# Splitting the second half's final FFN residual add across VectorE, ScalarE and GpSimd, and reordering ScalarE's early attention work

A Trainium2 kernel in raw Bass, reviewed for correctness before it was run.

## The reference

~~~python
import numpy as np
import jax
import jax.numpy as jnp
def _softmax(x, axis=-1):
    return jax.nn.softmax(x, axis=axis)
def _gelu(x):
    return jax.nn.gelu(x, approximate=True)
def _silu(x):
    return jax.nn.silu(x)
def _sigmoid(x):
    return jax.nn.sigmoid(x)
def _layernorm(x, axis=-1, eps=1e-05):
    m = jnp.mean(x, axis=axis, keepdims=True)
    v = jnp.var(x, axis=axis, keepdims=True)
    return (x - m) / jnp.sqrt(v + eps)
def _scatter_add(tgt, idx, src, axis=0):
    return tgt.at[idx].add(src)
def _segment_sum(src, seg, n):
    return jax.ops.segment_sum(src, seg, n)
kernel_name = 'mk_seq_preln_d2_jaxref_r8_e689bf'
def setup_inputs(seed: int=0):
    np.random.seed(seed)
    _w = jnp.asarray
    def _L0_attn_setup():
        import jax, jax.numpy as jnp
        import numpy as np
        E = 256
        H = 3
        key = jax.random.key(seed)
        ks = jax.random.split(key, 6)
        B, N = (4, 256)
        x = jax.random.normal(ks[0], (B, N, E), dtype=jnp.float32)
        Wq = jax.random.normal(ks[1], (H, E, E), dtype=jnp.float32) * 0.02
        Wk = jax.random.normal(ks[2], (H, E, E), dtype=jnp.float32) * 0.02
        Wv = jax.random.normal(ks[3], (H, E, E), dtype=jnp.float32) * 0.02
        fc_w = jax.random.normal(ks[4], (E, E), dtype=jnp.float32) * 0.02
        fc_b = jax.random.normal(ks[5], (E,), dtype=jnp.float32) * 0.02
        return {'x': x, 'Wq': Wq, 'Wk': Wk, 'Wv': Wv, 'fc_w': fc_w, 'fc_b': fc_b}
    _L0_attn_in = _L0_attn_setup()
    def _L0_ffn_setup():
        import jax, jax.numpy as jnp
        import numpy as np
        D_MODEL = 256
        D_EXPERT = 1024
        EPS = 1e-08
        def ternary_quant(w):
            scale = jnp.mean(jnp.abs(w)) + EPS
            q = jnp.clip(jnp.round(w / scale), -1.0, 1.0) * scale
            return w + jax.lax.stop_gradient(q - w)
        key = jax.random.key(seed)
        k_x, k_up, k_gate, k_down = jax.random.split(key, 4)
        std_in = 1.0 / np.sqrt(D_MODEL)
        std_exp = 1.0 / np.sqrt(D_EXPERT)
        return {'x': jax.random.normal(k_x, (4, 256, D_MODEL), dtype=jnp.float32), 'W_up': jax.random.normal(k_up, (D_EXPERT, D_MODEL), dtype=jnp.float32) * std_in, 'W_gate': jax.random.normal(k_gate, (D_EXPERT, D_MODEL), dtype=jnp.float32) * std_in, 'W_down': jax.random.normal(k_down, (D_MODEL, D_EXPERT), dtype=jnp.float32) * std_exp}
    _L0_ffn_in = _L0_ffn_setup()
    def _L1_attn_setup():
        import jax, jax.numpy as jnp
        import numpy as np
        BATCH, SEQ, D_MODEL, N_HEADS, D_HEAD = (2, 256, 256, 16, 128)
        ATTN_SCALE = np.sqrt(D_HEAD).astype(np.float32)
        IGNORE = jnp.float32(-100000.0)
        key = jax.random.key(seed)
        ks = jax.random.split(key, 5)
        init = 1.0 / np.sqrt(D_MODEL)
        return {'x': jax.random.normal(ks[0], (BATCH, SEQ, D_MODEL), jnp.float32), 'W_Q': jax.random.normal(ks[1], (N_HEADS, D_MODEL, D_HEAD), jnp.float32) * init, 'W_K': jax.random.normal(ks[2], (N_HEADS, D_MODEL, D_HEAD), jnp.float32) * init, 'W_V': jax.random.normal(ks[3], (N_HEADS, D_MODEL, D_HEAD), jnp.float32) * init, 'W_O': jax.random.normal(ks[4], (N_HEADS, D_HEAD, D_MODEL), jnp.float32) * init, 'b_Q': jnp.zeros((N_HEADS, D_HEAD), jnp.float32), 'b_K': jnp.zeros((N_HEADS, D_HEAD), jnp.float32), 'b_V': jnp.zeros((N_HEADS, D_HEAD), jnp.float32), 'b_O': jnp.zeros((D_MODEL,), jnp.float32)}
    _L1_attn_in = _L1_attn_setup()
    def _L1_ffn_setup():
        import jax, jax.numpy as jnp
        import numpy as np
        QMAX = 127.0
        QMIN = -128.0
        key = jax.random.key(seed)
        k1, k2, k3 = jax.random.split(key, 3)
        B, N, D, O = (4, 512, 256, 256)
        x = jax.random.normal(k1, (B, N, D), dtype=jnp.float32)
        weight = jax.random.normal(k2, (O, D), dtype=jnp.float32)
        bias = jax.random.normal(k3, (O,), dtype=jnp.float32)
        return {'x': x, 'weight': weight, 'bias': bias}
    _L1_ffn_in = _L1_ffn_setup()
    _d = {'L0_attn_x': _L0_attn_in['x'], 'L0_attn_Wq': _L0_attn_in['Wq'], 'L0_attn_Wk': _L0_attn_in['Wk'], 'L0_attn_Wv': _L0_attn_in['Wv'], 'L0_attn_fc_w': _L0_attn_in['fc_w'], 'L0_attn_fc_b': _L0_attn_in['fc_b'], 'L0_ffn_W_up': _L0_ffn_in['W_up'], 'L0_ffn_W_gate': _L0_ffn_in['W_gate'], 'L0_ffn_W_down': _L0_ffn_in['W_down'], 'L1_attn_W_Q': _L1_attn_in['W_Q'], 'L1_attn_W_K': _L1_attn_in['W_K'], 'L1_attn_W_V': _L1_attn_in['W_V'], 'L1_attn_W_O': _L1_attn_in['W_O'], 'L1_attn_b_Q': _L1_attn_in['b_Q'], 'L1_attn_b_K': _L1_attn_in['b_K'], 'L1_attn_b_V': _L1_attn_in['b_V'], 'L1_attn_b_O': _L1_attn_in['b_O'], 'L1_ffn_weight': _L1_ffn_in['weight'], 'L1_ffn_bias': _L1_ffn_in['bias']}
    _x0 = _d['L0_attn_x']
    _d['L0_attn_x'] = jax.random.normal(jax.random.fold_in(jax.random.key(seed), 1), (2, 512, 256), dtype=_x0.dtype)
    del _x0
    return _d
def reference(L0_attn_x, L0_attn_Wq, L0_attn_Wk, L0_attn_Wv, L0_attn_fc_w, L0_attn_fc_b, L0_ffn_W_up, L0_ffn_W_gate, L0_ffn_W_down, L1_attn_W_Q, L1_attn_W_K, L1_attn_W_V, L1_attn_W_O, L1_attn_b_Q, L1_attn_b_K, L1_attn_b_V, L1_attn_b_O, L1_ffn_weight, L1_ffn_bias):
    def _L0_attn_ref(x, Wq, Wk, Wv, fc_w, fc_b):
        import jax, jax.numpy as jnp
        import numpy as np
        E = 256
        H = 3
        Q = jnp.einsum('bne,hde->hbnd', x, Wq)
        K = jnp.einsum('bne,hde->hbnd', x, Wk)
        V = jnp.einsum('bne,hde->hbnd', x, Wv)
        scale = 1.0 / jnp.sqrt(jnp.float32(E))
        scores = jnp.einsum('hbnd,hbmd->hbnm', Q, K) * scale
        w = jax.nn.softmax(scores, axis=2)
        attn = jnp.einsum('hbnm,hbmd->hbnd', w, V)
        mean = jnp.mean(attn, axis=0)
        return mean @ fc_w.T + fc_b
    def _L0_ffn_ref(x, W_up, W_gate, W_down):
        import jax, jax.numpy as jnp
        import numpy as np
        D_MODEL = 256
        D_EXPERT = 1024
        EPS = 1e-08
        def ternary_quant(w):
            scale = jnp.mean(jnp.abs(w)) + EPS
            q = jnp.clip(jnp.round(w / scale), -1.0, 1.0) * scale
            return w + jax.lax.stop_gradient(q - w)
        wu = ternary_quant(W_up)
        wg = ternary_quant(W_gate)
        wd = ternary_quant(W_down)
        up = jnp.einsum('bsd,ed->bse', x, wu)
        gate = jnp.einsum('bsd,ed->bse', x, wg)
        hidden = jax.nn.silu(up) * gate
        return jnp.einsum('bse,de->bsd', hidden, wd)
    def _L1_attn_ref(x, W_Q, W_K, W_V, W_O, b_Q, b_K, b_V, b_O):
        import jax, jax.numpy as jnp
        import numpy as np
        BATCH, SEQ, D_MODEL, N_HEADS, D_HEAD = (2, 256, 256, 16, 128)
        ATTN_SCALE = np.sqrt(D_HEAD).astype(np.float32)
        IGNORE = jnp.float32(-100000.0)
        q = jnp.einsum('bpd,hde->bphe', x, W_Q) + b_Q
        k = jnp.einsum('bpd,hde->bphe', x, W_K) + b_K
        v = jnp.einsum('bpd,hde->bphe', x, W_V) + b_V
        scores = jnp.einsum('bqhe,bkhe->bhqk', q, k) / ATTN_SCALE
        S = x.shape[1]
        causal = jnp.tril(jnp.ones((S, S), bool))
        scores = jnp.where(causal, scores, IGNORE)
        attn = jax.nn.softmax(scores, axis=-1)
        z = jnp.einsum('bkhe,bhqk->bqhe', v, attn)
        out = jnp.einsum('bqhe,hed->bqd', z, W_O) + b_O
        return out
    def _L1_ffn_ref(x, weight, bias):
        import jax, jax.numpy as jnp
        import numpy as np
        QMAX = 127.0
        QMIN = -128.0
        w_max = jnp.clip(jnp.max(jnp.abs(weight), axis=1, keepdims=True), 1e-08, None)
        w_scale = w_max / QMAX
        w_q = jnp.clip(jnp.round(weight / w_scale), QMIN, QMAX).astype(jnp.int8)
        w_scale = w_scale.squeeze(1).astype(jnp.float32)
        x_max = jnp.max(jnp.abs(x), axis=2, keepdims=True)
        x_scale = jnp.maximum(x_max / QMAX, 1e-12)
        x_q = jnp.clip(jnp.round(x / x_scale), QMIN, QMAX).astype(jnp.int8)
        acc = jnp.einsum('bnd,od->bno', x_q.astype(jnp.int32), w_q.astype(jnp.int32))
        y = acc.astype(jnp.float32) * x_scale.astype(jnp.float32) * w_scale[None, None, :]
        y = y + bias
        return y.astype(x.dtype)
    x = L0_attn_x
    x = x + _L0_attn_ref(_layernorm(x, axis=-1), L0_attn_Wq, L0_attn_Wk, L0_attn_Wv, L0_attn_fc_w, L0_attn_fc_b)
    x = x + _L0_ffn_ref(_layernorm(x, axis=-1), L0_ffn_W_up, L0_ffn_W_gate, L0_ffn_W_down)
    x = x + _L1_attn_ref(_layernorm(x, axis=-1), L1_attn_W_Q, L1_attn_W_K, L1_attn_W_V, L1_attn_W_O, L1_attn_b_Q, L1_attn_b_K, L1_attn_b_V, L1_attn_b_O)
    x = x + _L1_ffn_ref(_layernorm(x, axis=-1), L1_ffn_weight, L1_ffn_bias)
    return x
_drawn_inputs = setup_inputs
def setup_inputs(seed=0):
    import zlib
    import numpy as np
    out = dict(_drawn_inputs(seed))
    spreads = {'L1_attn_b_Q': (0.0, 0.328),
     'L1_attn_b_K': (0.0, 2.0),
     'L1_attn_b_V': (0.0, 0.1),
     'L1_attn_b_O': (0.0, 0.1)}
    factors = {'L0_attn_Wq': 8.0,
     'L0_attn_Wk': 8.0,
     'L0_attn_Wv': 6.303,
     'L0_attn_fc_w': 6.435,
     'L0_attn_fc_b': 3.244}
    for name, (base, spread) in spreads.items():
        noise = np.random.default_rng([zlib.crc32(name.encode()), seed]).standard_normal(out[name].shape)
        drawn = base * np.exp(spread * noise) if base else spread * noise
        out[name] = jnp.asarray(drawn.astype(out[name].dtype))
    for name, factor in factors.items():
        out[name] = (out[name] * factor).astype(out[name].dtype)
    return out
~~~

## The kernel before

This version passed the check below.

Parts that the change does not touch are left out, as marked.

~~~python
from contextlib import ExitStack
import concourse.bass as bass
from concourse import mybir
F32 = mybir.dt.float32
F32R = mybir.dt.float32r
BF16 = mybir.dt.bfloat16
ALU = mybir.AluOpType
ACT = mybir.ActivationFunctionType
AX = mybir.AxisListType
RADD = bass.bass_isa.ReduceOp.add
P = 128
D = 256
KD = D // P
HALVES = 2
SEQ = 512
CT = SEQ // P
TILES = HALVES * CT
EPS = 1e-5
H0 = 3
WARM = 8
DE = 1024
ECH = DE // P
FFN_STEPS = HALVES * ECH
QUAD = P // CT
V_GROUPS = 3
MOVED = 10
STORES = 16 * 2
LOADS = 16 * CT
H1 = 16
DH = 128
PAIRS = H1 // 2
WINDOWS = 2 * H1
QSCALE = float(1.0 / (DH ** 0.5))
MASKED = 1e30
HIGHEST = 3.0e38
W_COLS = KD * 2 * DH
PACK = 4 * W_COLS
BIASES = 6
QMAX = 127.0
QMIN = -128.0
ROUND = 1.5 * 2.0 ** 23
def build(nc, x, wq0, wk0, wv0, fcT, fcb, wupT, wgateT, wdownT, pack1, bias_all, bo1, qw, qb, out):
    ctx = ExitStack()
    with ctx:
        def sb(name, shape, dt=F32, where=ctx):
            return where.enter_context(nc.sbuf_tensor(name, shape, dt))
        def sem(name):
            return ctx.enter_context(nc.semaphore(name))
        X = sb("X", [P, TILES, D])
        XN = sb("XN", [P, CT, D])
# ... lines 51 to 111 left out
        BT = [sb(f"BT{i}", [P, MOVED, P], F32, memb) for i in range(2)]
        MV = [sb(f"MV{i}", [P, MOVED, P], F32, memb) for i in range(2)]
# ... lines 114 to 117 left out
        XQT = sb("XQT", [P, TILES, KD, P], BF16)
        OUT = sb("OUT", [P, TILES, D])
# ... lines 120 to 125 left out
        SM = sb("SM", [P, 2, SEQ])
        PR = sb("PR", [P, CT, SEQ])
# ... lines 128 to 130 left out
        SIL = sb("SIL", [P, 3, SEQ], F32, memf)
        HID = sb("HID", [P, 3, SEQ], F32, memf)
# ... lines 133 to 135 left out
        Z_hi = [sb(f"Z_hi{i}", [P, 2, SEQ], F32R) for i in range(2)]
        Z_lo = [sb(f"Z_lo{i}", [P, 2, SEQ], F32R) for i in range(2)]
        nmax1 = sb("nmax1", [P, CT])
        sum1 = sb("sum1", [P, CT])
        rec1 = sb("rec1", [P, CT])
        xam = sb("xam", [P, TILES])
        xs = sb("xs", [P, TILES])
        xinv = sb("xinv", [P, TILES])
        W_hi = [W_hi0, sb("W_hi1", [P, 3, KD, 2 * DH], F32R)]
        W_lo = [W_lo0, sb("W_lo1", [P, 3, KD, 2 * DH], F32R)]
        WO_hi = [WO_hi0, sb("WO_hi1", [P, 2, D], F32R)]
        WO_lo = [WO_lo0, sb("WO_lo1", [P, 2, D], F32R)]
        turned_dram = nc.dram_tensor("turned_dram", (2, P, MOVED, P), F32, kind="Internal").ap()
        bank = [ctx.enter_context(nc.psum_tensor(f"bank{i}", [P, 512], F32)) for i in range(8)]
        ld_x = [sem(f"ld_x{b}") for b in range(HALVES)]
        ld_qk0 = [sem(f"ld_qk0_{h}") for h in range(H0)]
        ld_v0 = [sem(f"ld_v0_{h}") for h in range(H0)]
        ld_fc, ld_bias, ld_qw = sem("ld_fc"), sem("ld_bias"), sem("ld_qw")
        warm_set = sem("warm_set")
        ld_w = [sem(f"ld_w{i}") for i in range(3)]
        ld_pack = [sem(f"ld_pack{i}") for i in range(4)]
        st_out = sem("st_out")
        table_set = sem("table_set")
        pool_step, consts, masks = sem("pool_step"), sem("consts"), sem("masks")
        ln_stats, ln_aggr, ln_var = sem("ln_stats"), sem("ln_aggr"), sem("ln_var")
        ln_rstd, ln_norm = sem("ln_rstd"), sem("ln_norm")
        xt_psum, xt_hi, xt_lo = sem("xt_psum"), sem("xt_hi"), sem("xt_lo")
        x_biased, x_added = sem("x_biased"), sem("x_added")
        qw_step, qw_diag = sem("qw_step"), sem("qw_diag")
        qw_psum, qw_done = sem("qw_psum"), sem("qw_done")
        pj0_psum, pj0_hi, pj0_done = sem("pj0_psum"), sem("pj0_hi"), sem("pj0_done")
        s0_psum, s0_max, s0_exp = sem("s0_psum"), sem("s0_max"), sem("s0_exp")
        e0_hi, e0_lo, r0 = sem("e0_hi"), sem("e0_lo"), sem("r0")
        o0_psum = sem("o0_psum")
        t_abs, t_sum, t_step, t_neg, t_ready = (sem(n) for n in ("t_abs", "t_sum", "t_step", "t_neg", "t_ready"))
        up_psum, gate_psum, silu_done, prod_done = (sem(n) for n in ("up_psum", "gate_psum", "silu_done", "prod_done"))
        hid_hi, hid_lo, down_done = sem("hid_hi"), sem("hid_lo"), sem("down_done")
        wa_hi, wa_dve, wa_pool = sem("wa_hi"), sem("wa_dve"), sem("wa_pool")
        wb_dve, wb_pool, bias_ready = sem("wb_dve"), sem("wb_pool"), sem("bias_ready")
        ld_bias1 = sem("ld_bias1")
        pj_psum, pj_hi, pj_lo = sem("pj_psum"), sem("pj_hi"), sem("pj_lo")
        s_psum, s_max, s_exp, s_rec, p_norm = (sem(n) for n in ("s_psum", "s_max", "s_exp", "s_rec", "p_norm"))
        t_psum, pt_hi, t_free = sem("t_psum"), sem("pt_hi"), sem("t_free")
        bt_done = sem("bt_done")
        stored = [sem(f"stored{i}") for i in range(2)]
        moved = [sem(f"moved{i}") for i in range(2)]
        mv_hi, mv_lo = sem("mv_hi"), sem("mv_lo")
        z_psum, z_hi, z_free = sem("z_psum"), sem("z_hi"), sem("z_free")
        o_psum, o_free = sem("o_psum"), sem("o_free")
        q_absmax, q_scale, q_inv, q_clip, q_round = (
            sem(n) for n in ("q_absmax", "q_scale", "q_inv", "q_clip", "q_round"))
        q_ready, qt_psum, qt_done, y_psum = (sem(n) for n in ("q_ready", "qt_psum", "qt_done", "y_psum"))
        y_scaled, y_weighted = sem("y_scaled"), sem("y_weighted")
        y_product = sem("y_product")
        y_done = sem("y_done")
        block = ctx.enter_context(nc.Block())
        def steps(text):
            return [(step[0], int(step[1])) for step in text.split()]
        FIRST_MOVED, LAST_MOVED = 0, WINDOWS - 7
        STEADY_PE = (steps("S0 Q0 S1 O0 S2 K1 S3 V2 B0"),
                     steps("S0 Q0 S1 O0 S2 K1 S3 V2 B0"))
        STEADY_ACT = (steps("S0 C3 C2 Q0 S1 C1 C0 S2 K1 S3 V2 B0"),
                      steps("S0 C3 C2 Q0 S1 C1 C0 S2 K1 S3 V2 B0"))
        STEADY_DVE = (steps("S0 Z0 U2 U3 W2 S1 Q0 S2 O0 G0 G1 G2 G3 R0 S3 K1 U0 U1 R1"),
                      steps("S0 Z0 U2 U3 W2 S1 G0 Q0 S2 O0 G1 G3 R0 S3 K1 G2 U0 U1 R1"))
        EVEN_PE = steps("T0 T1 S0 O0 T2 T3 S1 Q0 S2 O1 K1 A0 S3 V2")
        EVEN_ACT = steps("T0 T1 W2 S0 T2 T3 S1 Q0 S2 K1 A0 S3")
        EVEN_DVE = steps("T0 T1 S0 W2 O0 T2 T3 S1 Q0 S2 O1 R0 K1 S3 A0 R1")
        ODD_PE = steps("T0 T1 S0 Q0 T2 T3 S1 S2 K1 A0 S3 V2")
        ODD_ACT = steps("T0 T1 W2 S0 Q0 T2 T3 S1 S2 K1 A0 S3")
        PE_ORDER = {w: STEADY_PE[w % 2] for w in range(1, LAST_MOVED + 1)} | {
            0: steps("S0 S1 Q0 S2 K1 S3 V2"),
            WINDOWS - 6: steps("T0 T1 S0 O0 S1 T2 T3 Q0 S2 K1 B0 S3 V2 A0"),
            WINDOWS - 5: EVEN_PE,
            WINDOWS - 4: EVEN_PE,
            WINDOWS - 3: ODD_PE,
            WINDOWS - 2: steps("T0 T1 S0 S1 O0 S2 T2 T3 S3 O1"),
            WINDOWS - 1: steps("T0 T1 B0 T2 A0 T3 O0 A1 O1 I0 I1")}
        ACT_ORDER = {w: STEADY_ACT[w % 2] for w in range(1, LAST_MOVED + 1)} | {
            1: steps("S0 S1 Q0 S2 K1 C3 C2 C1 C0 S3 V2 B0"),
            0: steps("W2 S0 S1 Q0 S2 K1 S3 V2"),
            WINDOWS - 6: steps("T0 T1 S0 C3 C2 C1 C0 S1 T2 Q0 S2 T3 K1 B0 S3 A0"),
            WINDOWS - 5: EVEN_ACT,
            WINDOWS - 4: EVEN_ACT,
            WINDOWS - 3: ODD_ACT,
            WINDOWS - 2: steps("T0 T1 S0 S1 T2 S2 T3 W2 S3"),
            WINDOWS - 1: steps("T0 T1 B0 T2 A0 T3 A1 X0 I0 I1")}
        DVE_ORDER = {w: STEADY_DVE[w % 2] for w in range(1, LAST_MOVED)} | {
            1: steps("S0 Z0 U2 U3 W2 S1 G0 Q0 S2 O0 G1 G3 R0 S3 K1 G2 U0 U1 R1"),
            0: steps("U2 U3 S0 W2 S1 Q0 S2 R0 S3 K1 U0 U1 R1"),
            LAST_MOVED: steps("S0 Z0 U2 U3 W2 S1 G0 Q0 S2 O0 G1 G3 R0 S3 K1 G2 R1"),
            WINDOWS - 6: steps("S0 Z0 W2 T0 T1 O0 S1 G3 T2 Q0 S2 T3 R0 K1 B0 S3 R1 A0"),
            WINDOWS - 5: EVEN_DVE,
            WINDOWS - 4: steps("T0 T1 S0 W2 O0 T2 T3 S1 L0 Q0 S2 O1 L1 R0 K1 S3 A0 R1 L2"),
            WINDOWS - 3: steps("T0 T1 S0 W2 N0 Q0 T2 T3 S1 N1 S2 R0 K1 N2 S3 A0 R1 N3"),
            WINDOWS - 2: steps("T0 T1 S0 S1 X0 S2 T2 R0 T3 W2 S3 O0 R1 X1 X2 O1"),
            WINDOWS - 1: steps("T0 T1 B0 T2 A0 T3 X3 O0")}
        ORDERS = {"pe": PE_ORDER, "act": ACT_ORDER, "dve": DVE_ORDER}
        HALF_OF = [b for _ in range(PAIRS - 2) for b in range(HALVES)] + [0, 0, 1, 1]
        PAIR_OF = [p for p in range(PAIRS - 2) for _ in range(HALVES)] + [PAIRS - 2, PAIRS - 1] * 2
        FIRST_GROUP = [PAIR_OF.index(p) for p in range(PAIRS)]
        def place(w):
            return PAIR_OF[w // 2], HALF_OF[w // 2], w % 2
        def loads_v(w):
            return w % 2 == 0 and w // 2 + 1 in FIRST_GROUP[1:]
        def loads_k(w):
            return w % 2 == 1 and (w + 3) // 2 in FIRST_GROUP[1:]
# ... lines 243 to 267 left out
        LN_BANKS = {0: (0, 1), 1: (0, 1), 2: (0, 1), 3: (0, 1), 4: (0, 1), 5: (6, 7)}
        GF_USES = 2 * H0
# ... lines 270 to 275 left out
        QUANTISED = ((0, CT), (CT, CT + 2), (CT + 2, TILES))
        Y_BANKS = (1, 0, 1, 0, 2, 1, 3, 0)
# ... lines 278 to 280 left out
        GROUPS = ((0, CT), (CT, CT + 2), (CT + 2, TILES))
# ... lines 282 to 291 left out
        def _(sp):
# ... lines 293 to 296 left out
            for h in range(H0):
                sp.dma_start(Wv_sb[:, KD * h:KD * (h + 1), :],
                             wv0[h].rearrange("(k p) e -> p k e", p=P)).then_inc(ld_v0[h], 16)
            sp.dma_start(X[:, CT:TILES, :], x[1].rearrange("(c p) d -> p c d", p=P)).then_inc(ld_x[1], 16)
            for dst, row in ((fcb_bc, fcb), (bo_bc, bo1), (qb_bc, qb)):
                sp.dma_start(dst[:], row.rearrange("(a d) -> a d", a=1).to_broadcast([P, D])).then_inc(ld_bias, 16)
# ... lines 303 to 347 left out
            for ready, count, t0, t1 in stores:
                sp.wait_ge(ready, count)
                rows = slice(t0 % CT * P, (t0 % CT + t1 - t0) * P)
                sp.dma_start(out[t0 // CT, rows, :].rearrange("(c p) d -> p c d", p=P),
                             OUT[:, t0:t1, :]).then_inc(st_out, 16)
            sp.wait_ge(st_out, 16 * len(stores))
        @block.tensor
        def _(pe):
# ... lines 356 to 446 left out
            for s in range(steps0):
# ... lines 448 to 457 left out
                if s == H0:
                    pe.wait_ge(x_added, CT)
                    int8_weights()
                if s + 1 < steps0:
# ... lines 462 to 483 left out
            def down(q):
                b, e = divmod(q, ECH)
                pe.wait_ge(hid_lo, q + 1)
                if e == 0:
                    pe.wait_ge(x_added, CT * (HALVES + b))
                for c in range(CT):
                    dst = bank[6 + c // 2][:, (c % 2) * D:(c % 2 + 1) * D]
                    pe.matmul(dst, HID_hi[:, q % 3, c * P:(c + 1) * P], T_down[:, e, :],
                              start=(e == 0 and c % 2 == 0), stop=False, skip_group_check=True)
                    mm = pe.matmul(dst, HID_lo[:, q % 3, c * P:(c + 1) * P], T_down[:, e, :],
                                   start=False, stop=(e == ECH - 1), skip_group_check=True)
                mm.then_inc(down_done, 1)
            pe.wait_ge(t_ready, 3)
            for q in range(FFN_STEPS):
# ... lines 498 to 502 left out
                if q == FFN_STEPS - 3:
                    layernorm_turn(4)
            def project_qk(w, which):
                p, b, h = place(w)
                if 3 * w + which >= 2:
                    pe.wait_ge(pj_lo, 3 * w + which - 1)
                for k in range(KD):
                    cols = slice(h * DH, (h + 1) * DH)
# ... lines 511 to 641 left out
            project_v(0)
            pe.wait_ge(silu_done, FFN_STEPS)
            scores(0, 0)
            scores(0, 1)
# ... lines 646 to 657 left out
        def _(act):
# ... lines 659 to 679 left out
            for s in range(HALVES * H0):
# ... lines 681 to 690 left out
                def v_hi(m):
# ... lines 692 to 694 left out
                    act.activation(V0_hi[:, m, :], pj0_bank(use)[:, 0:D], ACT.Copy,
                                   scale=rec0[:, m:m + 1]).then_inc(pj0_hi, 1)
                exp0(0)
                if s == 0:
# ... lines 699 to 718 left out
            def silu(q):
                act.wait_ge(up_psum, q + 1)
                if q >= 3:
                    act.wait_ge(prod_done, q - 2)
                act.activation(SIL[:, q % 3, :], bank[2 + q % 2][:], ACT.Silu, scale=tscale[:, 0:1]).then_inc(silu_done, 1)
            def hidden_hi(q):
                act.wait_ge(prod_done, q + 1)
                if q >= 3:
                    act.wait_ge(down_done, q - 2)
                act.copy(HID_hi[:, q % 3, :], HID[:, q % 3, :]).then_inc(hid_hi, 1)
            act.wait_ge(consts, 1)
# ... lines 730 to 742 left out
            hidden_hi(FFN_STEPS - 1)
            def project_hi(w, which):
                p, b, h = place(w)
                act.wait_ge(pj_psum, 3 * w + which + 1)
                src = bank[(3 * w + which) % 2][:]
                if which == 2:
                    t0 = CT * (w // 2 % V_GROUPS) + 2 * h
                    ins = act.copy(V_hi[:, t0:t0 + 2, :].rearrange("p t e -> p (t e)"), src)
                else:
                    dst = (Q_hi, K_hi)[which][:, w % 2, :]
                    ins = act.activation(dst, src, ACT.Identity, bias=bias1[:, p, 2 * which + h:2 * which + h + 1],
                                         scale=1.0)
                ins.then_inc(pj_hi, 1)
            def exp1(w, c):
                act.wait_ge(s_max, 4 * w + c + 1)
                act.activation(PR[:, c, 0:(c + 1) * P], SM[:, c % 2, 0:(c + 1) * P], ACT.Exp,
                               bias=nmax1[:, c:c + 1], scale=-1.0, accum_out=sum1[:, c:c + 1]).then_inc(s_exp, 1)
            def probs_hi(w, c):
                act.wait_ge(t_psum, turns(w) + c + 1)
# ... lines 762 to 764 left out
                if c == CT - 1:
                    act.wait_ge(moved[w % 2], LOADS * ((w - FIRST_MOVED) // 2 + 1))
                act.copy(PT_hi[w % 2][:, 0:c + 1, c * P:(c + 1) * P], MV[w % 2][:, moved_blocks(c), :]).then_inc(mv_hi, 1)
            def z_high(w):
                p, b, h = place(w)
                g = w // 2
                act.wait_ge(z_psum, w + 1)
                act.activation(Z_hi[g % 2][:, h, :], bank[6][:], ACT.Identity, bias=bias1[:, p, 4 + h:5 + h],
                               scale=1.0).then_inc(z_hi, 1)
            def z_high_half(r):
                p, b, h = place(WINDOWS - 1)
                g = WINDOWS // 2 - 1
                cols = slice(2 * r * P, 2 * (r + 1) * P)
                act.wait_ge(z_psum, WINDOWS + r)
                act.activation(Z_hi[g % 2][:, h, cols], bank[2 + r][:, cols], ACT.Identity, bias=bias1[:, p, 4 + h:5 + h],
                               scale=1.0).then_inc(z_hi, 1)
            def quantised(g):
                t0, t1 = QUANTISED[g]
                act.wait_ge(q_round, g + 1)
                for t in range(t0, t1, 2):
                    act.activation(XQ_b[:, t:t + 2, :], XQ2[:, t % CT:t % CT + 2, :], ACT.Copy, bias=-ROUND,
                                   scale=1.0).then_inc(q_ready, 2)
            def int8_turned(g):
                for t in range(*QUANTISED[g], 2):
                    act.wait_ge(qt_psum, t + 2)
                    act.copy(XQT[:, t:t + 2, :, :].rearrange("p t k n -> p (t k n)"), q_bank(t, 2)).then_inc(qt_done, 2)
            act.wait_ge(bias_ready, 1)
            for which in range(3):
                project_hi(0, which)
            exp1(0, 0)
            exp1(0, 1)
            project_hi(1, 0)
            exp1(0, 2)
            project_hi(1, 1)
            exp1(0, 3)
            def scale_tokens():
                act.wait_ge(q_scale, 1)
                for t in range(CT):
                    act.wait_ge(y_psum, t + 1)
                    act.activation(OUT[:, t, :], bank[Y_BANKS[t]][:, 0:D], ACT.Copy,
                                   scale=xs[:, t:t + 1]).then_inc(y_scaled, 1)
            def window(w):
                p = PAIR_OF[w // 2]
                for kind, c in window_work("act", w):
                    if kind == "T":
                        probs_hi(w, c)
                    elif kind == "S":
                        exp1(w + 1, c)
                    elif kind == "A" and w < WINDOWS - 1:
                        z_high(w)
                    elif kind == "C":
                        moved_hi(w - 1, c)
                    elif kind == "A":
                        z_high_half(c)
                    elif kind == "B":
                        z_high(w - 1)
                    elif kind in "QKV":
                        project_hi(w + 2, c)
                    elif kind == "W":
                        if w == 0:
                            layernorm_hi(5)
                        project_hi(w + 1, c)
                    elif kind == "X":
                        quantised(0)
# ... lines 829 to 838 left out
        def _(pool):
# ... lines 840 to 853 left out
            def add_bias(k, bias, c0=0, c1=CT):
                b = k % 2
                pool.wait_ge(ln_norm, CT * k + c1)
                for c in range(c0, c1):
                    t = CT * b + c
                    pool.tensor_tensor(X[:, t, :], X[:, t, :], bias[:], ALU.add).then_inc(x_biased, 1)
            rstd(0)
            pool.wait_ge(ld_bias, 48)
# ... lines 862 to 878 left out
            def split_b(p):
                pool.wait_ge(wb_dve, p + 1)
                pool.tensor_tensor(WO_lo[p % 2][:].rearrange("p h o -> p (h o)"), stage[:, 3 * W_COLS:4 * W_COLS],
                                   WO_hi[p % 2][:].rearrange("p h o -> p (h o)"), ALU.subtract).then_inc(wb_pool, 1)
            for q in range(FFN_STEPS):
                pool.wait_ge(hid_hi, q + 1)
                if q >= 3:
                    pool.wait_ge(down_done, q - 2)
                pool.tensor_tensor(HID_lo[:, q % 3, :], HID[:, q % 3, :], HID_hi[:, q % 3, :],
                                   ALU.subtract).then_inc(hid_lo, 1)
# ... lines 889 to 892 left out
                if q == ECH + 3:
                    rstd(4)
                if q >= FFN_STEPS - CT:
                    add_bias(4, bo_bc, q - FFN_STEPS + CT, q - FFN_STEPS + CT + 1)
            def normalise(w, part):
                pool.wait_ge(s_rec, 2 * w + part + 1)
                if part == 0:
                    pool.tensor_tensor(PR[:, 0, 0:P], PR[:, 0, 0:P], rec1[:, 0:1].to_broadcast([P, P]),
                                       ALU.mult).then_inc(p_norm, 1)
                    for c in range(1, CT - 1):
                        pool.tensor_scalar(PR[:, c, 0:(c + 1) * P], PR[:, c, 0:(c + 1) * P], rec1[:, c:c + 1], 1.0,
                                           ALU.mult, ALU.mult).then_inc(p_norm, 1)
                else:
                    pool.tensor_tensor(PR[:, CT - 1, 0:P], PR[:, CT - 1, 0:P],
                                       rec1[:, CT - 1:CT].to_broadcast([P, P]), ALU.mult)
                    pool.tensor_scalar(PR[:, CT - 1, P:SEQ], PR[:, CT - 1, P:SEQ], rec1[:, CT - 1:CT], 1.0,
                                       ALU.mult, ALU.mult).then_inc(p_norm, 1)
            def moved_low(w):
                for c in reversed(range(CT)):
                    pool.wait_ge(mv_hi, CT * moved_windows(w) + CT - c)
                    pool.tensor_tensor(PT_lo[w % 2][:, 0:c + 1, c * P:(c + 1) * P], MV[w % 2][:, moved_blocks(c), :],
                                       PT_hi[w % 2][:, 0:c + 1, c * P:(c + 1) * P], ALU.subtract).then_inc(mv_lo, 1)
            def window(w):
                if by_dma(w - 1):
                    moved_low(w - 1)
                if loads_k(w):
                    split_a(PAIR_OF[(w + 3) // 2], 1)
                if loads_o(w):
                    split_b(loads_o(w))
                normalise(w + 1, 0)
                normalise(w + 1, 1)
                if loads_k(w):
                    split_a(PAIR_OF[(w + 3) // 2], 2)
                if w == WINDOWS - 4:
                    rstd(6)
            rstd(5)
            normalise(0, 0)
            normalise(0, 1)
            add_bias(5, bo_bc)
            split_b(0)
            for w in range(WINDOWS - 1):
                window(w)
            add_bias(6, qb_bc)
            rstd(7, 0, 2)
            rstd(7, 2, CT)
            for t in range(CT):
                pool.wait_ge(y_scaled, t + 1)
                pool.tensor_tensor(OUT[:, t, :], OUT[:, t, :], ws_bc[:], ALU.mult).then_inc(y_weighted, 1)
            add_bias(7, qb_bc, 0, 2)
            add_bias(7, qb_bc, 2, CT)
        @block.vector
        def _(dve):
            def ln_statistics(k, c0=0, c1=CT):
                b = k % 2
                for c in range(c0, c1):
                    dve.bn_stats(ln_st[:, c, :], X[:, CT * b + c, :]).then_inc(ln_stats, 1)
            def ln_variance(k, c0=0, c1=CT):
                dve.wait_ge(ln_stats, CT * k + c1)
                for c in range(c0, c1):
                    dve.bn_aggr(ln_mv[:, c, :], ln_st[:, c, :]).then_inc(ln_aggr, 1)
                dve.wait_ge(ln_aggr, CT * k + c1)
                dve.tensor_scalar(ln_ve[:, c0:c1], ln_mv[:, c0:c1, 1], EPS, None, ALU.add).then_inc(ln_var, 1)
            def ln_normalise(k, c0=0, c1=CT, part=0):
                b = k % 2
                dve.wait_ge(ln_rstd, k + 1 + part)
                for c in range(c0, c1):
                    dve.tensor_scalar(XN[:, c, :], X[:, CT * b + c, :], ln_mv[:, c, 0:1], ln_rs[:, c:c + 1],
                                      ALU.subtract, ALU.mult).then_inc(ln_norm, 1)
            def layernorm_lo(k, signals=(xt_lo, xt_lo)):
                b = k % 2
# ... lines 963 to 966 left out
            def int8_weights(step):
# ... lines 968 to 970 left out
                elif step == 1:
                    dve.wait_ge(qw_step, 1)
                    dve.tensor_scalar(qws[:], qam[:], 1e-8, 1.0 / QMAX, ALU.max, ALU.mult).then_inc(qw_step, 1)
                    dve.wait_ge(qw_step, 2)
                    dve.reciprocal(qinv[:], qws[:]).then_inc(qw_step, 1)
# ... lines 976 to 983 left out
                elif step == 3:
                    dve.wait_ge(qw_step, 5)
                    dve.tensor_scalar(qw_sb[:], qw_sb[:], QMIN, ROUND, ALU.max, ALU.add).then_inc(qw_step, 1)
                    dve.wait_ge(qw_step, 6)
                    dve.tensor_scalar(wq_b[:], qw_sb[:], ROUND, None, ALU.subtract).then_inc(qw_diag, 1)
# ... lines 989 to 995 left out
            for g in range(GF_USES):
                dve.wait_ge(pj0_hi, g + 1)
                dve.scalar_tensor_tensor(GF_lo[:, g, :, :].rearrange("p k e -> p (k e)"), pj0_bank(g)[:],
                                         1.0 / D ** 0.5 if g < H0 else 1.0 / H0,
                                         GF_hi[:, g, :, :].rearrange("p k e -> p (k e)"),
                                         ALU.mult, ALU.subtract).then_inc(pj0_done, 1)
                if g == H0 - 2:
                    dve.wait_ge(ld_x[0], 16)
# ... lines 1004 to 1029 left out
            def v_low(s, m):
# ... lines 1031 to 1033 left out
                dve.scalar_tensor_tensor(V0_lo[:, m, :], pj0_bank(use)[:, 0:D], rec0[:, m:m + 1], V0_hi[:, m, :],
                                         ALU.mult, ALU.subtract).then_inc(pj0_done, 1)
            def ternary_abs(i):
                dve.wait_ge(ld_w[i], 16)
                dve.tensor_reduce(w_abs[:, i:i + 1], wraw[:, i, :], AX.X, ALU.add,
                                  apply_absolute_value=True).then_inc(t_abs, 1)
            def ternary_scales():
                dve.wait_ge(t_sum, 1)
                dve.tensor_scalar(tscale[:], w_sum[:], 1.0 / (DE * D), 1e-8, ALU.mult, ALU.add).then_inc(t_step, 1)
                dve.wait_ge(t_step, 1)
                dve.tensor_scalar(thalf[:], tscale[:], 0.5, None, ALU.mult)
                dve.tensor_scalar(tnhalf[:], tscale[:], -0.5, None, ALU.mult)
                dve.tensor_scalar(gdscale[:], tscale[:, 1:2], tscale[:, 2:3], None, ALU.mult).then_inc(t_step, 1)
            def ternary(i, dst):
                dve.wait_ge(t_step, 2)
# ... lines 1049 to 1052 left out
                dve.scalar_tensor_tensor(dst, wraw[:, i, :], thalf[:, i:i + 1], tneg[:], ALU.is_gt,
                                         ALU.subtract).then_inc(t_ready, 1)
            def add_half(b, stage_no, scalar=None):
                if stage_no == 0:
                    dve.wait_ge(x_biased, CT * (b + 1))
                for c in range(CT):
                    t = CT * b + c
                    src = bank[6 + c // 2][:, (c % 2) * D:(c % 2 + 1) * D]
                    if scalar is None:
                        dve.tensor_tensor(X[:, t, :], src, X[:, t, :], ALU.add).then_inc(x_added, 1)
                    else:
                        dve.scalar_tensor_tensor(X[:, t, :], src, scalar, X[:, t, :], ALU.mult,
                                                 ALU.add).then_inc(x_added, 1)
                dve.wait_ge(x_added, CT * (HALVES * stage_no + b + 1))
            T_up2 = T_up[:].rearrange("p k e -> p (k e)")
            T_gate2 = T_gate[:].rearrange("p k e -> p (k e)")
# ... lines 1069 to 1121 left out
            def load_a(p, part):
# ... lines 1123 to 1126 left out
                if part == 0:
                    dve.tensor_scalar(high, raw, -QSCALE, None, ALU.mult).then_inc(wa_hi, 1)
                    dve.wait_ge(wa_hi, 3 * p + 1)
                    dve.scalar_tensor_tensor(low, raw, -QSCALE, high, ALU.mult, ALU.subtract).then_inc(wa_dve, 1)
                else:
                    dve.tensor_copy(high, raw).then_inc(wa_hi, 1)
            def scale_bias():
                dve.wait_ge(ld_bias1, 16)
                dve.tensor_scalar(bias1[:, :, 0:2], bias1[:, :, 0:2], -QSCALE, None, ALU.mult).then_inc(bias_ready, 1)
            def load_b(p):
                dve.wait_ge(ld_pack[3], 16 * p + 16)
# ... lines 1138 to 1142 left out
            for q in range(FFN_STEPS):
# ... lines 1144 to 1147 left out
                dve.tensor_tensor(HID[:, q % 3, :], bank[4 + q % 2][:], SIL[:, q % 3, :],
                                  ALU.mult).then_inc(prod_done, 1)
                if q == ECH - 2:
                    layernorm_lo(3)
# ... lines 1152 to 1162 left out
                if q == ECH + 1:
                    dve.wait_ge(down_done, ECH)
                    add_half(0, 1, gdscale[:, 0:1])
                if q == ECH + 2:
# ... lines 1167 to 1172 left out
                if q == FFN_STEPS - 2:
                    layernorm_lo(4)
            def project_lo(w, which):
                p, b, h = place(w)
                dve.wait_ge(pj_hi, 3 * w + which + 1)
                src = bank[(3 * w + which) % 2][:]
                if which == 2:
# ... lines 1180 to 1182 left out
                else:
                    hi, lo = ((Q_hi, Q_lo), (K_hi, K_lo))[which]
                    ins = dve.scalar_tensor_tensor(lo[:, w % 2, :], src, bias1[:, p, 2 * which + h:2 * which + h + 1],
                                                   hi[:, w % 2, :], ALU.add, ALU.subtract)
                ins.then_inc(pj_lo, 1)
            def max1(w, c):
# ... lines 1189 to 1193 left out
                dve.tensor_tensor_reduce(SM[:, c % 2, 0:n], s_bank(w, c)[:, 0:n], causal[:, SEQ - n:SEQ], 1.0,
                                         HIGHEST, ALU.add, ALU.min, nmax1[:, c:c + 1]).then_inc(s_max, 1)
            def recip1(w, part):
                c0, c1 = ((0, CT - 1), (CT - 1, CT))[part]
# ... lines 1198 to 1203 left out
                                  PT_hi[w % 2][:, 0:c + 1, c * P:(c + 1) * P], ALU.subtract).then_inc(t_free, 1)
            def turn_blocks(w, c):
                dve.wait_ge(p_norm, 4 * w + c + 1)
                if c == 0 and w >= FIRST_MOVED + 2:
                    dve.wait_ge(stored[w % 2], STORES * ((w - FIRST_MOVED) // 2))
                dve.transpose(BT[w % 2][:, moved_blocks(c), :],
                              PR[:, c, 0:(c + 1) * P].rearrange("p (j q) -> p j q", q=P)).then_inc(bt_done, 1)
            def z_low(w):
                p, b, h = place(w)
                g = w // 2
                dve.wait_ge(z_hi, w + 1)
                dve.scalar_tensor_tensor(Z_lo[g % 2][:, h, :], bank[6][:], bias1[:, p, 4 + h:5 + h], Z_hi[g % 2][:, h, :], ALU.add,
                                         ALU.subtract).then_inc(z_free, 1)
            def z_low_half(r):
                p, b, h = place(WINDOWS - 1)
                g = WINDOWS // 2 - 1
                cols = slice(2 * r * P, 2 * (r + 1) * P)
                dve.wait_ge(z_hi, WINDOWS + r)
                dve.scalar_tensor_tensor(Z_lo[g % 2][:, h, cols], bank[2 + r][:, cols], bias1[:, p, 4 + h:5 + h],
                                         Z_hi[g % 2][:, h, cols], ALU.add, ALU.subtract).then_inc(z_free, 1)
            def add_out(g, r):
                dve.wait_ge(o_psum, 2 * g + r + 1)
                rows = X[:, CT * HALF_OF[g] + 2 * r:CT * HALF_OF[g] + 2 * r + 2, :].rearrange("p t d -> p (t d)")
                dve.tensor_tensor(rows, out_bank(g, r)[:], rows, ALU.add).then_inc(o_free, 1)
            project_lo(0, 0)
            project_lo(0, 1)
            dve.wait_ge(down_done, FFN_STEPS)
            add_half(1, 1, gdscale[:, 0:1])
            max1(0, 0)
            max1(0, 1)
            project_lo(0, 2)
            ln_statistics(5)
            ln_variance(5)
            project_lo(1, 0)
            max1(0, 2)
            dve.wait_ge(xt_psum, 5)
            ln_normalise(5)
            project_lo(1, 1)
            recip1(0, 0)
            max1(0, 3)
            recip1(0, 1)
            turn_blocks(0, 0)
            turn_blocks(0, 1)
            def token_absmax(g):
                t0, t1 = GROUPS[g]
                dve.wait_ge(ln_norm, CT * 6 + t1)
                dve.tensor_reduce(xam[:, t0:t1], XN[:, t0 % CT:t0 % CT + t1 - t0, :], AX.X, ALU.max,
                                  apply_absolute_value=True).then_inc(q_absmax, 1)
            def token_scale(g):
                t0, t1 = GROUPS[g]
                dve.wait_ge(q_absmax, g + 1)
                dve.tensor_scalar(xs[:, t0:t1], xam[:, t0:t1], 1.0 / QMAX, 1e-12, ALU.mult, ALU.max).then_inc(q_scale, 1)
            def token_inverse(g):
                t0, t1 = GROUPS[g]
                dve.wait_ge(q_scale, g + 1)
                dve.reciprocal(xinv[:, t0:t1], xs[:, t0:t1]).then_inc(q_inv, 1)
            def clip_above(g):
                dve.wait_ge(q_inv, g + 1)
                if g == 1:
                    dve.wait_ge(q_round, 1)
                for t in range(*GROUPS[g]):
                    c = t % CT
                    last = dve.tensor_scalar(XQ1[:, c, :], XN[:, c, :], xinv[:, t:t + 1], QMAX, ALU.mult, ALU.min)
                last.then_inc(q_clip, 1)
            def clip_below(g):
# ... lines 1269 to 1271 left out
                if g == 1:
                    dve.wait_ge(q_ready, CT)
                dve.tensor_scalar(XQ2[:, c, :], XQ1[:, c, :], QMIN, ROUND, ALU.max, ALU.add).then_inc(q_round, 1)
            def dequantise(g):
                for t in range(*GROUPS[g]):
                    dve.wait_ge(y_psum, t + 1)
                    dve.scalar_tensor_tensor(OUT[:, t, :], bank[Y_BANKS[t]][:, 0:D], xs[:, t:t + 1], ws_bc[:],
                                             ALU.mult, ALU.mult).then_inc(y_product, 1)
            def finish(g):
                for t in range(*GROUPS[g]):
                    dve.wait_ge(*((y_weighted, t + 1) if t < CT else (y_product, t + 1 - CT)))
                    dve.wait_ge(x_biased, 2 * TILES + t + 1)
                    dve.tensor_tensor(OUT[:, t, :], OUT[:, t, :], X[:, t, :], ALU.add).then_inc(y_done, 1)
            b0_quantise = (token_absmax, token_scale, token_inverse, clip_above, clip_below)
            def window(w):
                for kind, c in window_work("dve", w):
# ... lines 1288 to 1305 left out
                    elif kind == "O":
                        if w == 3:
                            dve.wait_ge(x_biased, 2 * TILES)
                        add_out(*out_part(w, c))
                    elif kind in "QKV":
# ... lines 1311 to 1356 left out
def kernel(**inputs):
# ... lines 1358 to 1380 left out
    aps = [nc.dram_tensor(n, a.shape, mybir.dt.from_np(a.dtype), kind="ExternalInput").ap() for n, a in arrays.items()]
    out = nc.dram_tensor("out", (HALVES, SEQ, D), F32, kind="ExternalOutput").ap()
# ... lines 1383 to 1385 left out
~~~

## The change

The last FFN residual add for half 1 sat entirely on VectorE, just before the first attention scores. The change leaves tiles 4 and 5 (bank 6) on VectorE. ScalarE scales tiles 6 and 7 out of bank 7 into the still unused tail of `OUT`, and GpSimd adds them into `X`. Layernorm statistics for half 1 are split so that the first two tiles start early, and ScalarE's window 1 takes the steady order for the moved probabilities.

~~~diff
--- before.py
+++ after.py
@@ -159,9 +159,9 @@
         pool_step, consts, masks = sem("pool_step"), sem("consts"), sem("masks")
         ln_stats, ln_aggr, ln_var = sem("ln_stats"), sem("ln_aggr"), sem("ln_var")
         ln_rstd, ln_norm = sem("ln_rstd"), sem("ln_norm")
         xt_psum, xt_hi, xt_lo = sem("xt_psum"), sem("xt_hi"), sem("xt_lo")
-        x_biased, x_added = sem("x_biased"), sem("x_added")
+        x_biased, x_added, down_scaled = sem("x_biased"), sem("x_added"), sem("down_scaled")
         qw_step, qw_diag = sem("qw_step"), sem("qw_diag")
         qw_psum, qw_done = sem("qw_psum"), sem("qw_done")
         pj0_psum, pj0_hi, pj0_done = sem("pj0_psum"), sem("pj0_hi"), sem("pj0_done")
         s0_psum, s0_max, s0_exp = sem("s0_psum"), sem("s0_max"), sem("s0_exp")
@@ -211,9 +211,9 @@
             WINDOWS - 3: ODD_PE,
             WINDOWS - 2: steps("T0 T1 S0 S1 O0 S2 T2 T3 S3 O1"),
             WINDOWS - 1: steps("T0 T1 B0 T2 A0 T3 O0 A1 O1 I0 I1")}
         ACT_ORDER = {w: STEADY_ACT[w % 2] for w in range(1, LAST_MOVED + 1)} | {
-            1: steps("S0 S1 Q0 S2 K1 C3 C2 C1 C0 S3 V2 B0"),
+            1: steps("S0 C3 C2 Q0 S1 C1 C0 S2 K1 S3 V2 B0"),
             0: steps("W2 S0 S1 Q0 S2 K1 S3 V2"),
             WINDOWS - 6: steps("T0 T1 S0 C3 C2 C1 C0 S1 T2 Q0 S2 T3 K1 B0 S3 A0"),
             WINDOWS - 5: EVEN_ACT,
             WINDOWS - 4: EVEN_ACT,
@@ -788,10 +788,15 @@
                 for t in range(*QUANTISED[g], 2):
                     act.wait_ge(qt_psum, t + 2)
                     act.copy(XQT[:, t:t + 2, :, :].rearrange("p t k n -> p (t k n)"), q_bank(t, 2)).then_inc(qt_done, 2)
             act.wait_ge(bias_ready, 1)
-            for which in range(3):
-                project_hi(0, which)
+            project_hi(0, 0)
+            project_hi(0, 1)
+            act.wait_ge(down_done, FFN_STEPS)
+            for i in range(2):
+                act.activation(OUT[:, TILES - 2 + i, :], bank[7][:, i * D:(i + 1) * D], ACT.Copy,
+                               scale=gdscale[:, 0:1]).then_inc(down_scaled, 1)
+            project_hi(0, 2)
             exp1(0, 0)
             exp1(0, 1)
             project_hi(1, 0)
             exp1(0, 2)
@@ -924,8 +929,12 @@
                 if loads_k(w):
                     split_a(PAIR_OF[(w + 3) // 2], 2)
                 if w == WINDOWS - 4:
                     rstd(6)
+            for i in range(2):
+                pool.wait_ge(down_scaled, i + 1)
+                pool.tensor_tensor(X[:, TILES - 2 + i, :], OUT[:, TILES - 2 + i, :], X[:, TILES - 2 + i, :],
+                                   ALU.add).then_inc(x_added, 1)
             rstd(5)
             normalise(0, 0)
             normalise(0, 1)
             add_bias(5, bo_bc)
@@ -1227,13 +1236,18 @@
                 dve.tensor_tensor(rows, out_bank(g, r)[:], rows, ALU.add).then_inc(o_free, 1)
             project_lo(0, 0)
             project_lo(0, 1)
             dve.wait_ge(down_done, FFN_STEPS)
-            add_half(1, 1, gdscale[:, 0:1])
+            for t in (CT, CT + 1):
+                dve.scalar_tensor_tensor(X[:, t, :], bank[6][:, (t - CT) * D:(t - CT + 1) * D], gdscale[:, 0:1],
+                                         X[:, t, :], ALU.mult, ALU.add).then_inc(x_added, 1)
             max1(0, 0)
             max1(0, 1)
+            dve.wait_ge(x_added, CT * 2 * HALVES - 2)
+            ln_statistics(5, 0, 2)
             project_lo(0, 2)
-            ln_statistics(5)
+            dve.wait_ge(x_added, CT * 2 * HALVES)
+            ln_statistics(5, 2, CT)
             ln_variance(5)
             project_lo(1, 0)
             max1(0, 2)
             dve.wait_ge(xt_psum, 5)
~~~

## The check

The check is the build for the chip, then a run in the instruction-level simulator with its race detector on. The run must end, and the outputs must be finite and agree with the reference within bounds. The ways it can end:

A. it passes
B. a data race: two accesses to the same memory (SBUF, PSUM or DRAM) that nothing orders, a PSUM bank conflict among them
C. a semaphore race: a wait that different increments can meet, or an increment or clear that is not ordered with a wait and can change what the wait sees
D. deadlock or hang: instructions wait on each other for ever, whether the build finds the cycle, the simulator stops, or the run times out
E. NaN or inf turns up in an output or on the way
F. wrong values: finite, but they differ from the reference by more than the check allows
G. a read of memory that was never written or still holds another tile's data, or an access out of bounds
H. the build refuses the kernel: no space, an operand or instruction that the hardware rules do not allow, or a check of the builder such as low-precision accumulation
I. the chip stops the program with an error

## The review, before the run

**Banks 6 and 7.** `down` puts chunk c in `bank[6 + c // 2]`, so tiles 4 and 5 are in bank 6 and tiles 6 and 7 (`TILES - 2 + i`) in bank 7. VectorE reads only bank 6 and ScalarE only bank 7, so they do not collide. Both wait `down_done` at 16, after the last matmul. The visible next write to these banks is the turn for layernorm 5 (`LN_BANKS` 5 is (6, 7)). It follows `ln_norm`, which follows VectorE's `wait_ge(x_added, CT * 2 * HALVES)`. That wait includes the GpSimd adds, which follow `down_scaled`, so ScalarE's read of bank 7 is covered.

**`gdscale` on ScalarE.** VectorE signals it through `t_step`, waits `t_step` 2 before producing `t_ready`, and PE waits `t_ready` 3 before any `down`. ScalarE's `down_done` wait inherits that order.

**`OUT` tiles 6 and 7 as scratch.** ScalarE writes, GpSimd reads after `down_scaled` i+1, and `dequantise` rewrites them far later, behind `x_added` 16. Safe. The shapes are [128, 256] fp32 everywhere, and all operands start at partition 0.

**`X` tiles 6 and 7.** They were last written by `add_half(1, 0)`. PE waits `x_added` 12 before the b = 1 `down`, so GpSimd's update is ordered after those writes. `add_bias(5)` follows on GpSimd after `ln_norm`, itself after `x_added` 16.

**Deadlock.** ScalarE waits `down_done` 16 after `hidden_hi(15)` and two projections. PE's last `down` needs only `hid_lo` 16. `project_v(0)` needs `pj_lo` 1, which VectorE gives before its own wait. GpSimd's `down_scaled` wait needs only ScalarE. No cycle found.

**ScalarE window 1.** C3 now comes before Q0, as in every later odd window up to `LAST_MOVED`. `moved[0]` depends on the transposes of window 0, whose last two are at the head of VectorE's window 0. This may stall but finds no loop in the code shown.

**Numerics.** Scaling followed by an fp32 add replaces one instruction that multiplies and adds. Any difference is rounding only.

**`x_added`, the least trusted place.** Before the change VectorE alone incremented it: 4, 8, 12, 16. Now, from 12, VectorE adds two (tiles 4 and 5) and GpSimd adds two (tiles 6 and 7). Nothing orders the two pairs: both descend from `down_done` 16 by separate routes, one directly and one through `down_scaled`.

The earlier waits at 4, 8 and 12 are safe, because GpSimd's increments come after the last `down`. The wait at 16 needs all four, so it is unambiguous.

The new `dve.wait_ge(x_added, CT * 2 * HALVES - 2)` is a wait for 14. It can be met by two VectorE increments, by one from each engine, or by both GpSimd ones. It guards `ln_statistics(5, 0, 2)`, which reads `X` tiles 4 and 5 that VectorE itself has just written. If GpSimd's increments fill the count, those writes have no completion guarantee. The Trainium skill's VectorE page says queue order and the drain do not make a same-engine read-after-write safe without a semaphore.

Likely timing does favour VectorE. Its two ops come to about 0.8 µs, and GpSimd's first add must follow a ScalarE pass of similar order. `max1(0, 0)` and `max1(0, 1)` also intervene. But that is timing, not order. `max1` as shown signals `s_max`, and no visible line before `ln_statistics(5, 0, 2)` waits on the tile 4 and 5 writes other than this ambiguous threshold.

Elsewhere the kernel gives each compute engine its own semaphore where partial counts matter (`y_weighted` against `y_product`, `wa_dve` against `wa_pool`). This wait departs from that. A detector reasoning about which increments can satisfy a wait should report it. A separate semaphore for GpSimd's adds would remove the ambiguity.

Chances: A 0.16, B 0.07, C 0.71, D 0.02, E 0.005, F 0.015, G 0.01, H 0.005, I 0.005.

Forecast: C.

## The result

The version failed with a semaphore race.

~~~text
SemaphoreRace: DVE (I-6365) waits for semaphore $133 x_added >= 14, which can be met by DVE (I-6356) (incremented it to 13), DVE (I-6357) (incremented it to 14) and also by Pool (I-5415) (incremented it to 15), Pool (I-5417) (incremented it to 16): on hardware the wait may pass after either.
~~~

## The repair

A later version passed the same check. Against the failing version:

~~~diff
--- before.py
+++ after.py
@@ -155,18 +155,19 @@
         ld_w = [sem(f"ld_w{i}") for i in range(3)]
         ld_pack = [sem(f"ld_pack{i}") for i in range(4)]
         st_out = sem("st_out")
         table_set = sem("table_set")
         pool_step, consts, masks = sem("pool_step"), sem("consts"), sem("masks")
         ln_stats, ln_aggr, ln_var = sem("ln_stats"), sem("ln_aggr"), sem("ln_var")
         ln_rstd, ln_norm = sem("ln_rstd"), sem("ln_norm")
         xt_psum, xt_hi, xt_lo = sem("xt_psum"), sem("xt_hi"), sem("xt_lo")
         x_biased, x_added, down_scaled = sem("x_biased"), sem("x_added"), sem("down_scaled")
+        x_completed = sem("x_completed")
         qw_step, qw_diag = sem("qw_step"), sem("qw_diag")
         qw_psum, qw_done = sem("qw_psum"), sem("qw_done")
         pj0_psum, pj0_hi, pj0_done = sem("pj0_psum"), sem("pj0_hi"), sem("pj0_done")
         s0_psum, s0_max, s0_exp = sem("s0_psum"), sem("s0_max"), sem("s0_exp")
         e0_hi, e0_lo, r0 = sem("e0_hi"), sem("e0_lo"), sem("r0")
         o0_psum = sem("o0_psum")
         t_abs, t_sum, t_step, t_neg, t_ready = (sem(n) for n in ("t_abs", "t_sum", "t_step", "t_neg", "t_ready"))
         up_psum, gate_psum, silu_done, prod_done = (sem(n) for n in ("up_psum", "gate_psum", "silu_done", "prod_done"))
         hid_hi, hid_lo, down_done = sem("hid_hi"), sem("hid_lo"), sem("down_done")
@@ -927,19 +928,19 @@
                 normalise(w + 1, 0)
                 normalise(w + 1, 1)
                 if loads_k(w):
                     split_a(PAIR_OF[(w + 3) // 2], 2)
                 if w == WINDOWS - 4:
                     rstd(6)
             for i in range(2):
                 pool.wait_ge(down_scaled, i + 1)
                 pool.tensor_tensor(X[:, TILES - 2 + i, :], OUT[:, TILES - 2 + i, :], X[:, TILES - 2 + i, :],
-                                   ALU.add).then_inc(x_added, 1)
+                                   ALU.add).then_inc(x_completed, 1)
             rstd(5)
             normalise(0, 0)
             normalise(0, 1)
             add_bias(5, bo_bc)
             split_b(0)
             for w in range(WINDOWS - 1):
                 window(w)
             add_bias(6, qb_bc)
             rstd(7, 0, 2)
@@ -1239,19 +1240,19 @@
             dve.wait_ge(down_done, FFN_STEPS)
             for t in (CT, CT + 1):
                 dve.scalar_tensor_tensor(X[:, t, :], bank[6][:, (t - CT) * D:(t - CT + 1) * D], gdscale[:, 0:1],
                                          X[:, t, :], ALU.mult, ALU.add).then_inc(x_added, 1)
             max1(0, 0)
             max1(0, 1)
             dve.wait_ge(x_added, CT * 2 * HALVES - 2)
             ln_statistics(5, 0, 2)
             project_lo(0, 2)
-            dve.wait_ge(x_added, CT * 2 * HALVES)
+            dve.wait_ge(x_completed, 2)
             ln_statistics(5, 2, CT)
             ln_variance(5)
             project_lo(1, 0)
             max1(0, 2)
             dve.wait_ge(xt_psum, 5)
             ln_normalise(5)
             project_lo(1, 1)
             recip1(0, 0)
             max1(0, 3)
~~~

## Which parts matter

Each of these was run through the same check:

- only the part of the repair at lines 164 to 164 (from `qw_step, qw_diag = sem("qw_step"), sem("qw_diag")`) of the failing version: failed with a semaphore race, as before
- the repair without its part at lines 936 to 936 (from `ALU.add).then_inc(x_added, 1)`) of the failing version: failed with a semaphore race, as before
- the repair without its part at lines 1248 to 1248 (from `dve.wait_ge(x_added, CT * 2 * HALVES)`) of the failing version: deadlocked ("DeadlockException: Deadlock detected! / simulate(): machine quiescent with 72 timeline(s) still parked — deadlock: /   core 0 I-1660: parked on DeviceAcquire { device: Engine { engine: PE, component: WAIT_STAGE }, role: OTHER, parts: DeviceParts { mask: 65535, mode: 0 } }")

## Why

**The count before the racy wait.** `add_half` signals `x_added` once per tile, and it waits `CT * (HALVES * stage_no + b + 1)`, which gives 4, 8, 12 and 16. The change replaces the fourth call. Three calls remain and leave the semaphore at 12, which agrees with the message, where the next increment makes it 13.

**The lines at fault.** From 12, two engines increment the same semaphore. VectorE runs `for t in (CT, CT + 1):` with `.then_inc(x_added, 1)` for tiles 4 and 5. GpSimd runs `for i in range(2):` with `ALU.add).then_inc(x_added, 1)` for tiles 6 and 7. VectorE then waits `dve.wait_ge(x_added, CT * 2 * HALVES - 2)`, which is 4·2·2 − 2 = 14, and reads tiles 4 and 5 in `ln_statistics(5, 0, 2)`.

Any two of the four increments reach 14. In the simulated run VectorE came first (13 and 14), then the Pool engine (15 and 16). No line orders GpSimd's adds after VectorE's. GpSimd waits only `down_scaled`, which ScalarE raises after `down_done`; VectorE starts from `down_done` directly. That is the message: the wait for 14 can be met by VectorE's I-6356 and I-6357 and also by the Pool engine's I-5415 and I-5417.

The later wait for 16 was not ambiguous, since it needs all four increments.

**What the repair does.** It has three parts:
- It declares `x_completed`.
- It moves GpSimd's two increments to `x_completed`.
- It turns the wait for 16 into `dve.wait_ge(x_completed, 2)`.

`x_added` now ends at 14, and only VectorE's two new increments can take it from 12 to 14. The unchanged wait for 14 therefore means that tiles 4 and 5 are done. `x_completed` is raised only by GpSimd, so 2 means that tiles 6 and 7 are done before `ln_statistics(5, 2, CT)` reads them. This cures the fault rather than silencing the check, because each threshold now names a fixed set of increments.

**What the part runs decide.**
- The declaration alone failed with the race as before, since nothing used the new semaphore.
- The repair without the moved increments also raced as before. GpSimd still fed `x_added`, so this part removes the race.
- The repair without the changed wait deadlocked. In VectorE's code the two increments come first, then the wait for 14, then `project_lo(0, 2)`, then the wait for 16. With GpSimd's two increments gone, `x_added` can reach only 14 by then. VectorE stops at the wait for 16, and everything it would signal afterwards is missing. The report prints one of 72 parked timelines, a PE instruction parked on the PE's wait stage; which line that is, and which semaphore lies behind it, is not shown.

So the changed wait does not remove the race by itself; it must accompany the moved increments.

**Lines that the repair leaves as they are.** The repair leaves alone ScalarE's scaling through `down_scaled`, the scratch use of `OUT` tiles 6 and 7, the reordered window 1 in `ACT_ORDER` and the split of `ln_statistics`. All of them are in the version that passed.

**Not settled.** No run shows GpSimd's increments arriving first, nor a wrong output. Dropping the wait for 14 and keeping one wait for 16 before both statistics calls would also leave no ambiguous threshold, at the price of the early start (not run).

## On a chip

The wait could pass on a chip after GpSimd's increments, as the tool message says, but harm here is doubtful. The readers are on VectorE, behind the writes and with `max1(0, 0)` and `max1(0, 1)` between, and the Trainium skill's page "VectorE: DVE Perf Modes" reports that one intervening Vector op removed the stale reads it measured. That is a measurement and not a guarantee, and no chip run of this kernel is shown.

## The review in hindsight

The forecast and the cause were right. The deciding step was to write the increments out from 12 and list what satisfies 14: "It can be met by two VectorE increments, by one from each engine, or by both GpSimd ones." It also separated the safe threshold, since "The wait at 16 needs all four, so it is unambiguous", and it proposed the cure that the repair uses, a separate semaphore for GpSimd's adds. The timing estimate, that VectorE would probably come first, agrees with the order in the message, and the review rightly refused to take that as an ordering.

One flaw is small. The review cited the VectorE page for "queue order and the drain do not make a same-engine read-after-write safe without a semaphore" but left out the same passage's measurement that one intervening Vector op also removed the stale read. It mentioned the two `max1` calls only as timing. This leaves the likely harm on a chip unweighed; it does not alter the forecast.

## What to carry to other kernels

When work is moved from one engine to another, check whether the moved instruction still increments a semaphore that the first engine also raises. For every wait below the full total, list all sets of increments that can reach it: if unordered engines can fill the count in different ways, the threshold names no particular event, even if the simulated order is the intended one. If the increments are split over one semaphore per engine, recheck every wait that counted the old ones at the same time: moving only the increments left a wait here that could never be met, and a wait that stood for both engines must still be covered for both, as the kept wait for 14 and the wait on `x_completed` do together here.
